# A change to a kernel

A Trainium2 kernel in raw Bass. Each change is traced through the code before it is run; then its result is given, and at the end why.

## The inputs

From the reference program:

~~~python
kernel_name = 'mk_gnn_ffn_d4_gnn_r32_0ce687'
~~~

The reference program's inputs, by name, type and shape:

~~~text
x: float32 [3125, 256]
src: int32 [53125]
dst: int32 [53125]
edge_type_8: int32 [53125]
edge_weight: float32 [53125]
node_type_4: int32 [3125]
L0_gnn_W: float32 [256, 256]
L0_gnn_b: float32 [256]
L0_ffn_gate_w: float32 [256, 16]
L0_ffn_gate_b: float32 [16]
L0_ffn_w1: float32 [16, 256, 512]
L0_ffn_b1: float32 [16, 512]
L0_ffn_w2: float32 [16, 512, 256]
L0_ffn_b2: float32 [16, 256]
L0_ffn_gamma: float32 [256]
L0_ffn_beta: float32 [256]
L1_gnn_W: float32 [256, 256]
L1_gnn_b: float32 [256]
L1_gnn_W1: float32 [256, 256]
L1_gnn_b1: float32 [256]
L1_gnn_W2: float32 [256, 256]
L1_gnn_b2: float32 [256]
L1_ffn_Wg: float32 [256, 8]
L1_ffn_bg: float32 [8]
L1_ffn_bias: float32 [8]
L1_ffn_W1: float32 [8, 256, 512]
L1_ffn_b1: float32 [8, 512]
L1_ffn_W2: float32 [8, 512, 256]
L1_ffn_b2: float32 [8, 256]
L2_gnn_Wk: float32 [4, 256, 256]
L2_gnn_bk: float32 [4, 256]
L2_gnn_Wq: float32 [4, 256, 256]
L2_gnn_bq: float32 [4, 256]
L2_gnn_Wv: float32 [4, 256, 256]
L2_gnn_bv: float32 [4, 256]
L2_gnn_Wa: float32 [4, 256, 256]
L2_gnn_ba: float32 [4, 256]
L2_gnn_rel_att: float32 [8, 8, 32, 32]
L2_gnn_rel_msg: float32 [8, 8, 32, 32]
L2_gnn_rel_pri: float32 [8, 8]
L2_gnn_skip: float32 [4]
L2_ffn_Wr: float32 [256, 8]
L2_ffn_br: float32 [8]
L2_ffn_W1: float32 [8, 256, 256]
L2_ffn_b1: float32 [8, 256]
L2_ffn_g1: float32 [8, 256]
L2_ffn_be1: float32 [8, 256]
L2_ffn_m1: float32 [8, 256]
L2_ffn_v1: float32 [8, 256]
L2_ffn_W2: float32 [8, 256, 256]
L2_ffn_b2: float32 [8, 256]
L2_ffn_g2: float32 [8, 256]
L2_ffn_be2: float32 [8, 256]
L2_ffn_m2: float32 [8, 256]
L2_ffn_v2: float32 [8, 256]
L2_ffn_Wo: float32 [8, 256, 256]
L2_ffn_bo: float32 [8, 256]
L3_gnn_W0: float32 [256, 256]
L3_gnn_as0: float32 [4, 64]
L3_gnn_ad0: float32 [4, 64]
L3_gnn_b0: float32 [256]
L3_gnn_W1: float32 [256, 256]
L3_gnn_as1: float32 [4, 64]
L3_gnn_ad1: float32 [4, 64]
L3_gnn_b1: float32 [256]
L3_gnn_W2: float32 [256, 256]
L3_gnn_as2: float32 [1, 256]
L3_gnn_ad2: float32 [1, 256]
L3_gnn_b2: float32 [256]
L3_ffn_W_gat: float32 [256, 16]
L3_ffn_att_src: float32 [4, 4]
L3_ffn_att_dst: float32 [4, 4]
L3_ffn_b_gat: float32 [16]
L3_ffn_ln_gamma: float32 [16]
L3_ffn_ln_beta: float32 [16]
L3_ffn_W1: float32 [4, 256, 512]
L3_ffn_b1: float32 [4, 512]
L3_ffn_W2: float32 [4, 512, 256]
L3_ffn_b2: float32 [4, 256]
L3_ffn_edge_index: int32 [2, 32768]
~~~

## The kernel

This version passes the check below. Parts that the changes do not touch are left out, as marked.

~~~python
from contextlib import ExitStack
import numpy as np
import concourse.bass as bass
from concourse import mybir
P = 128
N = 3125
D = 256
TILES = (N + P - 1) // P
NP = TILES * P
LAST = N - (TILES - 1) * P
KC = D // P
CHUNK = 512
# ... lines 13 to 15 left out
I32 = mybir.dt.int32
ALU = mybir.AluOpType
ACT = mybir.ActivationFunctionType
AX = mybir.AxisListType.X
LN_EPS = 1e-5
class Chain:
    def __init__(self, eng, sem, base=0):
        self.eng, self.sem, self.n = eng, sem, base
# ... lines 24 to 27 left out
    def mark(self, instruction):
        instruction.then_inc(self.sem, 1)
        self.n = self.n + 1
    def settle(self):
        self.eng.wait_ge(self.sem, self.n)
class Semaphores:
    MOST = 100
    def __init__(self):
        self.held, self.stack, self.kept = [], ExitStack(), ExitStack()
    def take(self, nc, ctx, stage, begins=True):
        if begins and len(self.held) > self.MOST:
            self.clear(nc)
        def sem(name, pool_dma=False):
            if pool_dma:
                return self.kept.enter_context(nc.semaphore(f"{stage}_{name}"))
            self.held.append(self.stack.enter_context(nc.semaphore(f"{stage}_{name}")))
            return self.held[-1]
# ... lines 45 to 49 left out
            def _(sp):
                at = 0
                for n in range(1, len(held) + 1):
                    if n == len(held) or held[n] != held[n - 1] + 1:
                        sp.sem_clear(range(held[at], held[n - 1] + 1))
                        at = n
# ... lines 56 to 60 left out
        self.nc, self.dram = nc, dram
        sb = lambda name, shape, dt=F32: ctx.enter_context(nc.sbuf_tensor(name, shape, dt))
# ... lines 63 to 67 left out
        self.ident = sb("identity", [P, P])
# ... lines 69 to 73 left out
def tools(nc, ctx, stage):
    sb = lambda name, shape, dt=F32: ctx.enter_context(nc.sbuf_tensor(f"{stage}_{name}", shape, dt))
    ps = lambda name, shape, dt=F32: ctx.enter_context(nc.psum_tensor(f"{stage}_{name}", shape, dt))
    sem = SEMAPHORES.take(nc, ctx, stage)
    return sb, ps, sem
def load_nodes(nc, st, stage, x):
    with ExitStack() as ctx:
        sb, ps, sem = tools(nc, ctx, stage)
# ... lines 82 to 84 left out
            def _(dve):
                nc.vector.memset(st.x[:, TILES - 1, :], 0.0).then_inc(cleared, 1)
                nc.vector.memset(st.ones_row[:, :], 1.0).then_inc(cleared, 1)
            @block.sync
            def _(sp):
                full = N - LAST
                sp.dma_start(st.x[:, 0:TILES - 1, :], x[0:full, :].rearrange("(t p) f -> p t f", p=P)).then_inc(loaded, 16)
                sp.wait_ge(cleared, 2)
                sp.dma_start(st.x[0:LAST, TILES - 1, :], x[full:N, :]).then_inc(loaded, 16)
                sp.wait_ge(loaded, 32)
            @block.gpsimd
            def _(pool):
                nc.gpsimd.memset(st.ident[:, :], 0.0).then_inc(ident_ready, 1)
                pool.wait_ge(ident_ready, 1)
                nc.gpsimd.affine_select(out=st.ident[:, :], in_=st.ident[:, :], compare_op=ALU.not_equal, fill=1.0,
                                        base=0, pattern=[[-1, P]], channel_multiplier=1).then_inc(ident_ready, 1)
                pool.wait_ge(ident_ready, 2)
def store_nodes(nc, st, stage, out):
    with ExitStack() as ctx:
        sb, ps, sem = tools(nc, ctx, stage)
        stored = sem("stored")
        with nc.Block() as block:
            @block.sync
            def _(sp):
                full = N - LAST
                sp.dma_start(out[0:full, :].rearrange("(t p) f -> p t f", p=P), st.x[:, 0:TILES - 1, :]).then_inc(stored, 16)
                sp.dma_start(out[full:N, :], st.x[0:LAST, TILES - 1, :]).then_inc(stored, 16)
                sp.wait_ge(stored, 32)
def norm_nodes(nc, st, stage, src, dst, transpose, scale=None):
    with ExitStack() as ctx:
        sb, ps, sem = tools(nc, ctx, stage)
# ... lines 116 to 119 left out
        turned = ps("turned", [P, 4, 4, P])
        chain, normed, transposed, copied = sem("chain"), sem("normed"), sem("transposed"), sem("copied")
# ... lines 122 to 166 left out
        sb, ps, sem = tools(nc, ctx, stage)
        turned = ps("turned", [P, 4, 4, P])
# ... lines 169 to 179 left out
            def _(act):
                for t in range(0, TILES, 2):
                    act.wait_ge(transposed, t + 1)
                    nc.scalar.copy(st.aT[:, :, t * P:(t + 1) * P], turned[:, t % 4, 0:KC, :]).then_inc(copied_by_act, 1)
            @block.vector
            def _(dve):
                for t in range(1, TILES, 2):
                    dve.wait_ge(transposed, t + 1)
                    nc.vector.tensor_copy(st.aT[:, :, t * P:(t + 1) * P], turned[:, t % 4, 0:KC, :]).then_inc(copied_by_dve, 1)
def linear_nodes(nc, st, stage, weight, bias, width, finish):
    with ExitStack() as ctx:
        sb, ps, sem = tools(nc, ctx, stage)
        w = sb("weight", [P, KC, width])
        b = sb("bias", [1, width]) if bias is not None else None
        acc = ps("acc", [P, 4, CHUNK])
        loaded, chain, multiplied, finished = sem("loaded"), sem("chain"), sem("multiplied"), sem("finished")
        extra = finish.prepare(nc, ctx, stage) if hasattr(finish, "prepare") else None
        with nc.Block() as block:
            @block.sync
            def _(sp):
                sp.dma_start(w[:, :, :], weight.rearrange("(c p) m -> p c m", p=P)).then_inc(loaded, 16)
                if b is not None:
                    sp.dma_start(b[0:1, :], bias.rearrange("(o m) -> o m", o=1)).then_inc(loaded, 16)
            @block.tensor
            def _(pe):
                pe.wait_ge(loaded, 16 if b is None else 32)
                for t in range(TILES):
                    if t >= 4:
                        pe.wait_ge(finished, t - 3)
                    for c in range(KC):
                        last = nc.tensor.matmul(acc[:, t % 4, 0:width], st.aT[:, c, t * P:(t + 1) * P], w[:, c, :],
                                                start=(c == 0), stop=(b is None and c == KC - 1))
                    if b is not None:
                        last = nc.tensor.matmul(acc[:, t % 4, 0:width], st.ones_row[0:1, 0:P], b[0:1, :],
                                                start=False, stop=True)
                    last.then_inc(multiplied, 1)
            @block.vector
            def _(dve):
                link = Chain(dve, chain)
                for t in range(TILES):
                    dve.wait_ge(multiplied, t + 1)
                    finish(nc, link, t, acc[:, t % 4, 0:width], extra).then_inc(finished, 1)
def route_top2(nc, link, v, experts, logits, gates):
    shape = [P, TILES, experts]
    wide = lambda a: a.unsqueeze(2).to_broadcast(shape)
    top1, top2, m, hot1, hot2, work, rank = v
    link(nc.vector.tensor_reduce(top1[:, :], logits[:, :, :], AX, ALU.max))
    source, top = logits, top1
    for hot in (hot1, hot2):
# ... lines 229 to 238 left out
class Experts:
    def __init__(self, experts, hidden, router, router_bias, layers, w_out, b_out, top2, func, norms=None, router_bias2=None):
        self.experts, self.hidden, self.router, self.router_bias = experts, hidden, router, router_bias
        self.layers, self.w_out, self.b_out, self.top2, self.func = layers, w_out, b_out, top2, func
        self.norms, self.router_bias2 = norms, router_bias2
def gate_nodes(nc, st, stage, ex, gates, given=None):
    E = ex.experts
    with ExitStack() as ctx:
        sb, ps, sem = tools(nc, ctx, stage)
# ... lines 248 to 252 left out
        v += [sb(n, [P, TILES, E]) for n in ("hot1", "hot2", "work", "rank")]
        ranks = sb("ranks", [P, E], I32)
        acc = ps("acc", [P, 512])
        acc3 = acc[:, 0:TILES * E].rearrange("p (t e) -> p t e", e=E)
        loaded, chain, multiplied, ranked, shifted, exped = (
            sem(n) for n in ("loaded", "chain", "multiplied", "ranked", "shifted", "exped"))
        biases = [] if given is not None else [ex.router_bias] + ([ex.router_bias2] if ex.router_bias2 is not None else [])
        with nc.Block() as block:
            @block.sync
            def _(sp):
                if given is not None:
                    return
                sp.dma_start(w[:, :, :], ex.router.rearrange("(c p) m -> p c m", p=P)).then_inc(loaded, 16)
                for k, bias in enumerate(biases):
                    sp.dma_start(b[0:1, k, :], bias.rearrange("(o m) -> o m", o=1)).then_inc(loaded, 16)
            @block.gpsimd
            def _(pool):
                nc.gpsimd.iota(ranks[:, :], pattern=[[-1, E]], base=E, channel_multiplier=0).then_inc(ranked, 1)
            @block.tensor
            def _(pe):
# ... lines 273 to 275 left out
                for t in range(TILES):
# ... lines 277 to 279 left out
                    for k in range(len(biases)):
                        last = nc.tensor.matmul(acc3[:, t, :], st.ones_row[0:1, 0:P], b[0:1, k, :],
                                                start=False, stop=(k == len(biases) - 1))
                last.then_inc(multiplied, 1)
            @block.scalar
            def _(act):
                act.wait_ge(shifted, 1)
                if ex.top2:
                    nc.scalar.activation(v[1][:, :], v[1][:, :], ACT.Exp).then_inc(exped, 1)
                else:
                    nc.scalar.activation(g[:, :, :], g[:, :, :], ACT.Exp).then_inc(exped, 1)
            @block.vector
            def _(dve):
                link = Chain(dve, chain)
                wide = lambda a: a.unsqueeze(2).to_broadcast([P, TILES, E])
                top1, top2, m, hot1, hot2, work, rank = v
                dve.wait_ge(ranked, 1)
                link(nc.vector.tensor_copy(rank[:, :, :], ranks[:, :].unsqueeze(1).to_broadcast([P, TILES, E])))
                if given is None:
                    dve.wait_ge(multiplied, 1)
                link(nc.vector.tensor_copy(logits[:, :, :], acc3 if given is None else given[:, :, :]))
# ... lines 301 to 312 stand in the diff
                    dve.wait_ge(exped, 1)
                    link(nc.vector.tensor_reduce(m[:, :], g[:, :, :], AX, ALU.add))
                    link(nc.vector.reciprocal(m[:, :], m[:, :]))
                    link(nc.vector.tensor_tensor(gates[:, :, :].rearrange("p e t -> p t e"), g[:, :, :], wide(m[:, :]), ALU.mult))
def mix_experts(nc, st, stage, ex, gates, acc):
    E, H = ex.experts, ex.hidden
    HC = H // P
    L = len(ex.layers)
    with ExitStack() as ctx:
        sb, ps, sem = tools(nc, ctx, stage)
        w_first = sb("w_first", [P, 2, KC, H])
        w_mid = sb("w_mid", [P, 2, HC, H]) if L == 2 else None
        w_last = sb("w_last", [P, 2, HC, D])
        b_hidden = sb("b_hidden", [P, 2, L, HC])
        bn = sb("bn", [P, L, 5, E, HC]) if ex.norms else None
        scale_all = sb("scale_all", [P, L, E, HC]) if ex.norms else None
# ... lines 329 to 331 left out
        b_last = sb("b_last", [E, D])
        gatesT = sb("gates_transposed", [E, NP])
        gate_now = sb("gate_now", [P, 2, TILES])
        hidden = sb("hidden", [P, 2, HC, CHUNK])
        hidden2 = sb("hidden2", [P, 2, HC, CHUNK]) if L == 2 else None
        pre = ps("pre", [P, 4, CHUNK])
        post = ps("post", [P, 4, CHUNK])
        loads = 2 + L + (1 if L == 2 else 0)
        weights_loaded = [sem(f"weights_loaded{k}") for k in range(2)]
        bias_loaded, pre_ready, pre_used, post_ready, post_used, chain, act_chain, turned, gate_copied, bn_ready = (
            sem(n) for n in ("bias_loaded", "pre_ready", "pre_used", "post_ready", "post_used", "chain",
# ... lines 343 to 345 left out
        with nc.Block() as block:
            @block.sync
            def _(sp):
                sp.dma_start(b_last[:, :], ex.b_out).then_inc(bias_loaded, 16)
# ... lines 350 to 353 left out
                with sp.Fori(0, E // 2) as i:
                    for k in range(2):
                        sp.wait_ge(post_ready, (i * 2 + k) * TILES + 1)
                        e = i * 2 + k
                        one = lambda a: a[bass.ds(e, 1)]
                        sp.dma_start(w_first[:, k, :, :], one(ex.layers[0][0]).rearrange("o (c p) h -> p (o c) h", p=P)).then_inc(weights_loaded[k], 16)
                        sp.dma_start(w_last[:, k, :, :], one(ex.w_out).rearrange("o (p j) d -> p (o j) d", p=P)).then_inc(weights_loaded[k], 16)
                        for l in range(L):
                            sp.dma_start(b_hidden[:, k, l, :], one(ex.layers[l][1]).rearrange("o (p j) -> p (o j)", p=P)).then_inc(weights_loaded[k], 16)
                        if L == 2:
                            sp.dma_start(w_mid[:, k, :, :], one(ex.layers[1][0]).rearrange("o (p j) h -> p (o j) h", p=P)).then_inc(weights_loaded[k], 16)
            @block.tensor
            def _(pe):
                for t in range(TILES):
                    if t >= 4:
                        pe.wait_ge(post_used, t - 3)
                    nc.tensor.transpose(post[0:E, t % 4, 0:P], gates[:, :, t], st.ident[:, :]).then_inc(turned, 1)
                pe.wait_ge(bias_loaded, 16)
                pe.wait_ge(post_used, TILES)
                for t in range(TILES):
                    if t >= 4:
                        pe.wait_ge(post_used, TILES + t - 3)
                    nc.tensor.matmul(post[:, t % 4, 0:D], gatesT[:, t * P:(t + 1) * P], b_last[:, :],
                                     start=True, stop=True).then_inc(post_ready, 1)
                pe.wait_ge(post_used, 2 * TILES)
                pre_per, post_per = L * HC * NC, TILES
                with pe.Fori(0, E // 2) as i:
                    for k in range(2):
# ... lines 382 to 384 left out
                        for q, (at, n) in enumerate(CHUNKS):
                            for l in range(L):
# ... lines 387 to 390 left out
                                for j in range(HC):
                                    pe.wait_ge(pre_used, e * pre_per + n_pre + 1)
                                    C = KC if l == 0 else HC
                                    for c in range(C):
                                        last = nc.tensor.matmul(pre[:, n_pre % 4, 0:n], w[:, k, c, j:H:HC], src(c),
                                                                start=(c == 0), stop=(c == C - 1))
                                    last.then_inc(pre_ready, 1)
# ... lines 398 to 400 left out
                            for t in range(at // P, (at + n) // P):
                                pe.wait_ge(post_used, e * post_per + 2 * TILES + (t - 3 if t >= 4 else 0))
                                o = t * P - at
                                for j in range(HC):
                                    last = nc.tensor.matmul(post[:, t % 4, 0:D], top[:, q % 2, j, o:o + P], w_last[:, k, j, :],
# ... lines 406 to 473 left out
        sb, ps, sem = tools(nc, ctx, stage)
        g, b = sb("gamma", [P, D]), sb("beta", [P, D])
        stats, moments, rstd = sb("stats", [P, TILES, 6]), sb("moments", [P, TILES, 2]), sb("rstd", [P, TILES])
        loaded, chain, moments_ready, rooted = sem("loaded"), sem("chain"), sem("moments_ready"), sem("rooted")
        with nc.Block() as block:
            @block.sync
            def _(sp):
                sp.dma_start(g[:, :], gamma.partition_broadcast(P)).then_inc(loaded, 16)
                sp.dma_start(b[:, :], beta.partition_broadcast(P)).then_inc(loaded, 16)
            @block.scalar
            def _(act):
                act.wait_ge(moments_ready, 1)
                nc.scalar.activation(rstd[:, :], rstd[:, :], ACT.Sqrt).then_inc(rooted, 1)
# ... lines 487 to 518 left out
        sb, ps, sem = tools(nc, ctx, stage)
# ... lines 520 to 547 left out
        loaded, chain, consts, iotas = sem("loaded"), sem("chain"), sem("consts"), sem("iotas")
# ... lines 549 to 558 left out
        tick = sem("tick")
# ... lines 560 to 711 left out
def build_masks(nc, st, stage, table, mask):
    view = table[0:NP * NP, :].rearrange("(c p d) o -> p c (d o)", p=P, d=NP)
    with ExitStack() as ctx:
        sb, ps, sem = tools(nc, ctx, stage)
# ... lines 716 to 718 left out
        turned = ps("turned", [P, 4, 512])
        loaded = [sem(f"loaded{k}") for k in range(3)]
        stored = [sem(f"stored{k}") for k in range(2)]
        transposed, compared, diagonal, const = sem("transposed"), sem("compared"), sem("diagonal"), sem("const")
        groups = [(c, min(4, TILES - c)) for c in range(0, TILES, 4)]
        G = len(groups)
# ... lines 725 to 768 left out
        sb, ps, sem = tools(nc, ctx, stage)
        positive = sb("positive", [P, TILES])
        chain, floored, rooted = sem("chain"), sem("floored"), sem("rooted")
# ... lines 772 to 784 left out
            def _(act):
                act.wait_ge(floored, 2)
                for a in (st.deg_in, st.deg_weight):
                    nc.scalar.activation(a[:, :], a[:, :], ACT.Sqrt).then_inc(rooted, 1)
# ... lines 789 to 791 left out
        sb, ps, sem = tools(nc, ctx, stage)
        block_in = sb("block_in", [P, 3, TILES, P])
        acc = ps("acc", [P, 2, 512])
        loaded = [sem(f"loaded{k}") for k in range(3)]
        multiplied, finished, chain = sem("multiplied"), sem("finished"), sem("chain")
# ... lines 797 to 841 left out
    def __init__(self, dst, own, factor, bias):
        self.dst, self.own, self.factor, self.bias = dst, own, factor, bias
# ... lines 844 to 857 left out
        sb, ps, sem = tools(nc, ctx, stage)
        squares = sb("squares", [P, TILES, D])
        length = sb("length", [P, TILES])
        chain, summed, rooted = sem("chain"), sem("summed"), sem("rooted")
# ... lines 862 to 874 left out
            def _(act):
                act.wait_ge(summed, 1)
                nc.scalar.activation(length[:, :], length[:, :], ACT.Sqrt).then_inc(rooted, 1)
# ... lines 878 to 897 left out
        flat = st.b_flat[:, 0:TILES * self.cols].rearrange("p (t c) -> p t c", c=self.cols)
        self.flat = flat
# ... lines 900 to 903 left out
def attention_values(nc, st, stage, att, weight, att_src, att_dst, scores):
    H, W = att.heads, att.width
    HW = H * W
    with ExitStack() as ctx:
        sb, ps, sem = tools(nc, ctx, stage)
# ... lines 909 to 911 left out
        acc = ps("acc", [P, 4, CHUNK])
        loaded, chain, folded, multiplied, finished = (sem(n) for n in ("loaded", "chain", "folded", "multiplied", "finished"))
        with nc.Block() as block:
            @block.sync
            def _(sp):
                sp.dma_start(w[:, :, 0:HW], weight.rearrange("(c p) m -> p c m", p=P)).then_inc(loaded, 16)
                for n, a in enumerate((att_src, att_dst)):
                    sp.dma_start(vectors[:, n, :], a.rearrange("h w -> (h w)").partition_broadcast(P)).then_inc(loaded, 16)
# ... lines 920 to 944 left out
    H = att.heads
    with ExitStack() as ctx:
        sb, ps, sem = tools(nc, ctx, stage)
        more = sb("rows", [P, 2, NP]) if H > 2 else None
# ... lines 949 to 952 left out
        turned = ps("turned", [P, 4, 512])
        loaded = [sem(f"loaded{k}") for k in range(3)]
        chain, transposed, copied, reduced = (sem(n) for n in ("chain", "transposed", "copied", "reduced"))
        with nc.Block() as block:
            @block.sync
            def _(sp):
                for t in range(TILES):
                    if t >= 3:
                        sp.wait_ge(reduced, (t - 2) * H)
                    sp.dma_start(mask_in[:, t % 3, :], mask[t * P:(t + 1) * P, :]).then_inc(loaded[t % 3], 16)
# ... lines 963 to 1002 left out
def attention_sums(nc, st, stage, att, table, scores, shifts, finish):
    H, G = att.heads, len(att.groups)
    view = table[0:NP * NP, :].rearrange("(r d) o -> r (d o)", d=NP)
    with ExitStack() as ctx:
        sb, ps, sem = tools(nc, ctx, stage)
        rows = sb("rows", [P, 2, H, CHUNK])
# ... lines 1009 to 1012 left out
        acc = ps("acc", [P, 4, 512])
        turned = ps("turned", [P, 2, 512])
        final = ps("final", [P, 2, 512])
        loaded = [sem(f"loaded{k}") for k in range(4)]
        chain, transposed, copied, exped, weighed, summed, drained, final_ready, finished = (
            sem(n) for n in ("chain", "transposed", "copied", "exped", "weighed", "summed", "drained", "final_ready", "finished"))
        used = sem("used")
# ... lines 1020 to 1123 left out
    def __init__(self, att, target, bias, add=False):
        self.att, self.target, self.bias, self.add = att, target, bias, add
# ... lines 1126 to 1136 left out
        H, W = self.att.heads, self.att.width
        bias, _, inverse, average = extra
# ... lines 1139 to 1151 left out
        sb, ps, sem = tools(nc, ctx, stage)
        chain, clipped, exped = sem("chain"), sem("clipped"), sem("exped")
# ... lines 1154 to 1166 left out
            def _(act):
                for n, t in enumerate(range(0, TILES, 5)):
                    act.wait_ge(clipped, n + 1)
                    nc.scalar.activation(st.b[:, t:t + 5, :], st.b[:, t:t + 5, :], ACT.Exp).then_inc(exped, 1)
def attend(nc, st, stage, att, table, mask, weight, att_src, att_dst, finish):
    with ExitStack() as ctx:
        sb, ps, sem = tools(nc, ctx, stage)
        scores = sb("scores", [P, TILES, 2, att.heads])
# ... lines 1175 to 1189 left out
TYPES, RELATIONS, HEADS = 4, 8, 8
# ... lines 1191 to 1196 left out
        sb, ps, sem = tools(nc, ctx, stage)
        w = sb("weight", [P, TYPES, KC, D])
        b = sb("bias", [1, TYPES, D])
        acc = ps("acc", [P, 2, TYPES, 512])
        loaded, chain, multiplied, finished = sem("loaded"), sem("chain"), sem("multiplied"), sem("finished")
        with nc.Block() as block:
            @block.sync
            def _(sp):
                for k in range(TYPES):
                    sp.dma_start(w[:, k, :, :], weight[k].rearrange("(c p) m -> p c m", p=P)).then_inc(loaded, 16)
                    sp.dma_start(b[0:1, k, :], bias[k:k + 1, :]).then_inc(loaded, 16)
# ... lines 1208 to 1237 left out
        sb, ps, sem = tools(nc, ctx, stage)
        kinds = sb("kinds", [P, TILES], I32)
        kinds_f = sb("kinds_f", [P, TILES])
        gate = sb("gate", [P, TYPES])
        cleared, loaded, chain, gated = sem("cleared"), sem("loaded"), sem("chain"), sem("gated")
# ... lines 1243 to 1252 left out
            def _(act):
                act.wait_ge(loaded, 48)
                nc.scalar.activation(gate[:, :], gate[:, :], ACT.Sigmoid).then_inc(gated, 1)
# ... lines 1256 to 1270 left out
        sb, ps, sem = tools(nc, ctx, stage)
        stored = sem("stored")
        with nc.Block() as block:
            @block.sync
            def _(sp):
                sp.dma_start(table.rearrange("(t p) f -> p t f", p=P), src[:, :, :]).then_inc(stored, 16)
                sp.wait_ge(stored, 16)
def relate_rows(nc, st, stage, relation, priority, table):
    with ExitStack() as ctx:
        sb, ps, sem = tools(nc, ctx, stage)
        blocks = sb("blocks", [P, KC, RELATIONS, P])
        pri = sb("pri", [P, RELATIONS, HEADS])
        rows = sb("rows", [P, 2, RELATIONS, D])
        acc = ps("acc", [P, 2, 4, 512])
        cleared, loaded, ready, chain, multiplied = (sem(n) for n in ("cleared", "loaded", "ready", "chain", "multiplied"))
        stored = [sem(f"stored{k}") for k in range(2)]
# ... lines 1287 to 1322 left out
            def _(act):
                for t in range(TILES):
                    if t >= 2:
                        act.wait_ge(stored[t % 2], 16 * (t // 2))
                    copy_half(act, nc.scalar.copy, copied[0], t, 0)
# ... lines 1328 to 1346 left out
        sb, ps, sem = tools(nc, ctx, stage)
        fill = sb("fill", [P, run])
        cleared, stored = sem("cleared"), sem("stored")
        with nc.Block() as block:
            @block.vector
            def _(dve):
                nc.vector.memset(fill[:, :], value).then_inc(cleared, 1)
# ... lines 1354 to 1366 left out
        sb, ps, sem = tools(nc, ctx, stage)
        raw = [sb(n, [P, cols + AHEAD], I32) for n in ("src_raw", "dst_raw", "kind_raw")]
        value = [sb(n, [P, cols + AHEAD]) for n in ("src_value", "dst_value", "kind_value")]
        cleared, loaded, chain = sem("cleared"), sem("loaded"), sem("chain")
        with nc.Block() as block:
            @block.sync
            def _(sp):
                sp.wait_ge(cleared, 3)
                for a, r in zip((src, dst, kind), raw):
                    sp.dma_start(r[0:full, 0:cols], a[0:full * cols].rearrange("(p c) -> p c", c=cols)).then_inc(loaded, 16)
                    if rest:
                        sp.dma_start(r[full:full + 1, 0:rest], a[full * cols:edges].rearrange("(o c) -> o c", o=1)).then_inc(loaded, 16)
# ... lines 1379 to 1392 left out
    RING = len(max_tables)
# ... lines 1394 to 1396 left out
        sb, ps, sem = tools(nc, ctx, stage)
# ... lines 1398 to 1401 left out
        index = sb("index", [P, RING, 3], I32)
# ... lines 1403 to 1538 left out
            def _(sp):
                for k, table in enumerate(max_tables):
                    sp.dma_start(part[:, k, :], view(table)).then_inc(loaded, 16)
                sp.wait_ge(chain, len(max_tables) - 1)
                sp.dma_start(view(max_tables[0]), part[:, 0, :]).then_inc(stored, 16)
                sp.wait_ge(stored, 16)
            @block.vector
            def _(dve):
                link = Chain(dve, chain)
                dve.wait_ge(loaded, 16 * len(max_tables))
                for k in range(1, len(max_tables)):
                    link(nc.vector.tensor_tensor(part[:, 0, :], part[:, 0, :], part[:, k, :], ALU.max))
# ... lines 1551 to 1669 left out
def average_segments(nc, st, stage, sum_tables, dst):
    view = [table[0:SEGMENTS, :].rearrange("(t p r) f -> t p r f", p=P, r=RELATIONS) for table in sum_tables]
    with ExitStack() as ctx:
# ... lines 1673 to 1679 left out
        chain, used = sem("chain"), sem("used")
        with nc.Block() as block:
            @block.sync
            def _(sp):
                for t in range(TILES):
                    if t >= 2:
                        sp.wait_ge(used, t - 1)
                    sp.dma_start(s[:, t % 2, :, :], view[0][t]).then_inc(loaded[t % 2], 16)
                    sp.dma_start(more[:, t % 2, :, :], view[1][t]).then_inc(loaded[t % 2], 16)
# ... lines 1689 to 1723 left out
def layer2_gnn(nc, st, d):
    dram = lambda name, rows, cols: nc.dram_tensor(name, (rows, cols), F32, kind="Internal").ap()
# ... lines 1726 to 1734 left out
    with ExitStack() as ctx:
        sb, ps, sem = tools(nc, ctx, "l2")
# ... lines 1737 to 1748 left out
        with ExitStack() as edges:
            own = lambda name, shape, dt=F32: edges.enter_context(nc.sbuf_tensor(f"l2_{name}", shape, dt))
            lists = own("lists", [P, cols + AHEAD, 3], I32)
            cells, scores = own("cells", [P, cols], I32), own("scores", [P, cols, HEADS])
# ... lines 1753 to 1760 left out
def score_experts(nc, st, stage, agg, gamma, beta, scores, heads, experts):
    W = heads * experts
    with ExitStack() as ctx:
        sb, ps, sem = tools(nc, ctx, stage)
# ... lines 1765 to 1768 left out
        with nc.Block() as block:
            @block.sync
            def _(sp):
                sp.dma_start(g[:, :], gamma.partition_broadcast(P)).then_inc(loaded, 16)
                sp.dma_start(b[:, :], beta.partition_broadcast(P)).then_inc(loaded, 16)
            @block.scalar
            def _(act):
                act.wait_ge(floored, 1)
                nc.scalar.activation(rstd[:, :], rstd[:, :], ACT.Sqrt).then_inc(rooted, 1)
            @block.vector
            def _(dve):
                link = Chain(dve, chain)
                by_node = lambda a: a[:, :].unsqueeze(2).to_broadcast([P, TILES, W])
                by_column = lambda a: a[:, :].unsqueeze(1).to_broadcast([P, TILES, W])
                v = agg[:, :, :]
                link(nc.vector.tensor_reduce(mean[:, :], v, AX, ALU.add))
                link(nc.vector.tensor_scalar(mean[:, :], mean[:, :], 1.0 / W, None, ALU.mult))
                link(nc.vector.tensor_tensor(v, v, by_node(mean), ALU.subtract))
                link(nc.vector.tensor_tensor(square[:, :, :], v, v, ALU.mult))
                link(nc.vector.tensor_reduce(rstd[:, :], square[:, :, :], AX, ALU.add))
                nc.vector.tensor_scalar(rstd[:, :], rstd[:, :], 1.0 / W, LN_EPS, ALU.mult, ALU.add).then_inc(floored, 1)
                dve.wait_ge(rooted, 1)
                link(nc.vector.reciprocal(rstd[:, :], rstd[:, :]))
                link(nc.vector.tensor_tensor(v, v, by_node(rstd), ALU.mult))
                dve.wait_ge(loaded, 32)
                link(nc.vector.tensor_tensor(v, v, by_column(g), ALU.mult))
# ... lines 1795 to 1816 stand in the diff
                 [(d["L2_ffn_W1"], d["L2_ffn_b1"]), (d["L2_ffn_W2"], d["L2_ffn_b2"])],
# ... lines 1818 to 1824 stand in the diff
    norm_nodes(nc, st, "f3_norm", st.x, st.a, True)
    att = Attention(st, heads, experts)
    with ExitStack() as ctx:
        sb, ps, sem = tools(nc, ctx, "f3")
        agg, scores = sb("agg", [P, TILES, heads * experts]), sb("expert_scores", [P, TILES, experts])
# ... lines 1830 to 1846 stand in the diff
        build_masks(nc, st, "mask", count_table, mask)
# ... lines 1848 to 1860 stand in the diff
    import numpy as _np
    import concourse.bacc as _bacc
    from concourse import mybir as _mybir
    from concourse.bass_utils import run_bass_kernel_spmd as _run
    nc = _bacc.Bacc("TRN2", target_bir_lowering=False, num_devices=1)
    arrays, d = {}, {}
    for name, value in inputs.items():
        a = _np.ascontiguousarray(value)
        arrays[f"in_{name}"] = a
        d[name] = nc.dram_tensor(f"in_{name}", a.shape, _mybir.dt.from_np(a.dtype), kind="ExternalInput").ap()
    out = nc.dram_tensor("out_nodes", inputs["x"].shape, _mybir.dt.float32, kind="ExternalOutput").ap()
# ... lines 1872 to 1874 stand in the diff
~~~

## The check

Each version is built for the chip and then run in the instruction-level simulator with its race detector on. The run must end, and the outputs must be finite and agree with the reference within bounds. A version can fail by a data race, a semaphore race, a deadlock, NaN or inf, wrong values, a read of memory that it has not written, or a refusal by the build. The simulator fills memory that was never written with NaN and refuses most reads of bytes that still belong to an earlier tile. The race detector takes semaphore waits and drains, with what follows from them, as order. Queue order serves between TensorE's matmuls and transposes, except in the row-tile case below; on another engine it does not order a compute instruction's write after an earlier compute instruction's read, whatever the distance. It also counts as data races, when nothing orders them, two engines on one PSUM bank and 32-partition quadrant, reads included; two matmuls from different row tiles of one tiling mode into one bank and quadrant; and two Pool instructions in which different Q7 cores both read or both write the same 16 partitions, the cores being counted from each operand's start partition. A wait on an engine's compute instruction covers its earlier compute instructions. Most reads of SBUF or PSUM bytes last written under another tensor's name are refused, padding included.

## Change 1, to the kernel above

~~~diff
--- before.py
+++ after.py
@@ -301,12 +301,12 @@
                 if ex.top2:
                     route_top2(nc, link, v, E, logits, g)
                     nc.vector.tensor_copy(m[:, :], m[:, :]).then_inc(shifted, 1)
+                    link.mark(nc.vector.tensor_copy(gates.hot[:, 0, :, :], hot1[:, :, :]))
+                    link.mark(nc.vector.tensor_copy(gates.hot[:, 1, :, :], hot2[:, :, :]))
                     dve.wait_ge(exped, 1)
                     link(nc.vector.tensor_scalar(m[:, :], top2[:, :], 1.0, None, ALU.add))
-                    link(nc.vector.reciprocal(m[:, :], m[:, :]))
-                    link(nc.vector.tensor_tensor(hot2[:, :, :], hot2[:, :, :], wide(top2[:, :]), ALU.mult))
-                    link(nc.vector.tensor_tensor(hot1[:, :, :], hot1[:, :, :], hot2[:, :, :], ALU.add))
-                    link(nc.vector.tensor_tensor(gates[:, :, :].rearrange("p e t -> p t e"), hot1[:, :, :], wide(m[:, :]), ALU.mult))
+                    link(nc.vector.reciprocal(gates.gate[:, 0, :], m[:, :]))
+                    link(nc.vector.tensor_tensor(gates.gate[:, 1, :], gates.gate[:, 0, :], top2[:, :], ALU.mult))
                 else:
                     link(nc.vector.tensor_reduce(m[:, :], logits[:, :, :], AX, ALU.max))
                     nc.vector.tensor_tensor(g[:, :, :], logits[:, :, :], wide(m[:, :]), ALU.subtract).then_inc(shifted, 1)
@@ -1795,22 +1795,22 @@
                 link(nc.vector.tensor_tensor(v, v, by_column(b), ALU.add))
                 link(nc.vector.tensor_reduce(scores[:, :, :], agg[:, :, :].rearrange("p t (h e) -> p t e h", h=heads), AX, ALU.add))
                 link(nc.vector.tensor_scalar(scores[:, :, :], scores[:, :, :], 1.0 / heads, None, ALU.mult))
-def mixture(nc, st, stage, ex, acc, given=None):
+def mixture(nc, st, stage, ex, acc):
     with ExitStack() as ctx:
         gates = ctx.enter_context(nc.sbuf_tensor(f"{stage}_gates", [P, ex.experts, TILES], F32))
-        gate_nodes(nc, st, stage + "_gate", ex, gates, given)
+        gate_nodes(nc, st, stage + "_gate", ex, gates)
         mix_experts(nc, st, stage + "_mix", ex, gates, acc)
-def layer0_ffn(nc, st, d):
+def layer0_ffn(nc, st, d, slots):
     ex = Experts(16, 512, d["L0_ffn_gate_w"], d["L0_ffn_gate_b"], [(d["L0_ffn_w1"], d["L0_ffn_b1"])],
                  d["L0_ffn_w2"], d["L0_ffn_b2"], True, ACT.Relu)
     norm_nodes(nc, st, "f0_norm", st.x, st.a, True)
-    mixture(nc, st, "f0", ex, st.a)
+    best_two(nc, st, "f0", ex, *slots, st.a)
     norm_add(nc, st, "f0_add", d["L0_ffn_gamma"], d["L0_ffn_beta"])
-def layer1_ffn(nc, st, d):
+def layer1_ffn(nc, st, d, slots):
     ex = Experts(8, 512, d["L1_ffn_Wg"], d["L1_ffn_bg"], [(d["L1_ffn_W1"], d["L1_ffn_b1"])],
                  d["L1_ffn_W2"], d["L1_ffn_b2"], True, ACT.Relu, router_bias2=d["L1_ffn_bias"])
     norm_nodes(nc, st, "f1_norm", st.x, st.a, True)
-    mixture(nc, st, "f1", ex, st.x)
+    best_two(nc, st, "f1", ex, *slots, st.x)
 def layer2_ffn(nc, st, d):
     norms = [[d[f"L2_ffn_{a}{l}"] for a in ("g", "be", "m", "v")] for l in (1, 2)]
     ex = Experts(8, 256, d["L2_ffn_Wr"], d["L2_ffn_br"],
@@ -1818,7 +1818,7 @@
                  d["L2_ffn_Wo"], d["L2_ffn_bo"], False, ACT.Relu, norms=norms)
     norm_nodes(nc, st, "f2_norm", st.x, st.a, True)
     mixture(nc, st, "f2", ex, st.x)
-def layer3_ffn(nc, st, d, table, mask):
+def layer3_ffn(nc, st, d, table, mask, slots):
     heads, experts = d["L3_ffn_att_src"].shape
     ex = Experts(experts, 512, None, None, [(d["L3_ffn_W1"], d["L3_ffn_b1"])],
                  d["L3_ffn_W2"], d["L3_ffn_b2"], True, ACT.Gelu)
@@ -1830,17 +1830,18 @@
         attend(nc, st, "f3a", att, table, mask, d["L3_ffn_W_gat"], d["L3_ffn_att_src"], d["L3_ffn_att_dst"],
                Averaged(att, agg, d["L3_ffn_b_gat"]))
         score_experts(nc, st, "f3_scores", agg, d["L3_ffn_ln_gamma"], d["L3_ffn_ln_beta"], scores, heads, experts)
-        transpose_nodes(nc, st, "f3_turn", st.a)
-        mixture(nc, st, "f3", ex, st.x, given=scores)
+        best_two(nc, st, "f3", ex, *slots, st.x, given=scores)
 def network(nc, d, out):
     SEMAPHORES.__init__()
     with ExitStack() as ctx:
         dram = lambda name, shape, dt=F32: nc.dram_tensor(name, shape, dt, kind="Internal").ap()
         count_table, weight_table, count_table2 = (dram(n, (CELLS, 1)) for n in ("edge_counts", "edge_weights", "edge_counts2"))
         mask, mask2 = dram("edge_mask", (NP, NP), BF16), dram("edge_mask2", (NP, NP), BF16)
+        slots = dram("slot_rows", ((WINDOWS + RING3) * P, D)), dram("slot_outs", (WINDOWS * P, D))
         st = State(nc, ctx, d)
         load_nodes(nc, st, "load", d["x"])
         fill_tables(nc, "clear", [count_table, weight_table, count_table2], 0.0, 10)
+        fill_tables(nc, "clear_slots", slots[:1], 0.0, RING3)
         pairs = d["L3_ffn_edge_index"]
         build_tables(nc, st, "build", d["src"], d["dst"], d["edge_weight"], pairs[0, :], pairs[1, :],
                      count_table, weight_table, count_table2)
@@ -1848,13 +1849,13 @@
         build_masks(nc, st, "mask2", count_table2, mask2)
         degree_factors(nc, st, "factors")
         layer0_gnn(nc, st, d, count_table)
-        layer0_ffn(nc, st, d)
+        layer0_ffn(nc, st, d, slots)
         layer1_gnn(nc, st, d, weight_table)
-        layer1_ffn(nc, st, d)
+        layer1_ffn(nc, st, d, slots)
         layer2_gnn(nc, st, d)
         layer2_ffn(nc, st, d)
         layer3_gnn(nc, st, d, count_table, mask)
-        layer3_ffn(nc, st, d, count_table2, mask2)
+        layer3_ffn(nc, st, d, count_table2, mask2, slots)
         store_nodes(nc, st, "store", out)
         SEMAPHORES.clear(nc)
 def kernel(**inputs):
@@ -1872,3 +1873,257 @@
     network(nc, d, out)
     r = _run(nc, [arrays], core_ids=[0])
     return r.results[0]["out_nodes"]
+RING3 = 3
+windows_of = lambda experts: -(-((2 * TILES * P + experts * (P - 1)) // P) // RING3) * RING3
+WINDOWS = windows_of(16)
+class Picks:
+    def __init__(self, nc, ctx, stage, experts):
+        sb = lambda name, shape, dt=F32: ctx.enter_context(nc.sbuf_tensor(f"{stage}_{name}", shape, dt))
+        self.windows = windows_of(experts)
+        self.hot = sb("hot", [P, 2, TILES, experts])
+        self.gate = sb("gate", [P, 2, TILES])
+        self.place = sb("place", [P, 2, TILES], I32)
+        self.owners = sb("owners", [P, self.windows + 2, 2])
+def number_slots(nc, st, stage, ex, picks):
+    E, W = ex.experts, picks.windows + 2
+    TE = TILES * E
+    with ExitStack() as ctx:
+        sb, ps, sem = tools(nc, ctx, stage)
+        both = sb("both", [P, TILES, E])
+        before = sb("before", [P, P])
+        ones = sb("ones", [P, P])
+        numbers_i, numbers = sb("numbers_i", [P, W], I32), sb("numbers", [P, W])
+        lane_i, lane = sb("lane_i", [P, 1], I32), sb("lane", [P, 1])
+        starts = sb("starts", [P, TILES + 1, E])
+        beyond = sb("beyond", [P, E, TILES])
+        used = sb("used", [P, E])
+        first = sb("first", [P, E + 1])
+        rank = sb("rank", [P, TILES, E])
+        slot = sb("slot", [P, 2, TILES])
+        passed = sb("passed", [P, W, E])
+        ranks, totals = ps("ranks", [P, 512]), ps("totals", [P, 512])
+        consts, chain, summed, counted = sem("consts"), sem("chain"), sem("summed"), sem("counted")
+        with nc.Block() as block:
+            @block.gpsimd
+            def _(pool):
+                nc.gpsimd.iota(numbers_i[:, :], pattern=[[1, W]], base=0, channel_multiplier=0).then_inc(consts, 1)
+                nc.gpsimd.iota(lane_i[:, :], pattern=[[0, 1]], base=0, channel_multiplier=1).then_inc(consts, 1)
+                nc.gpsimd.memset(ones[:, :], 1.0).then_inc(consts, 1)
+                nc.gpsimd.memset(before[:, :], 1.0).then_inc(consts, 1)
+                pool.wait_ge(consts, 4)
+                nc.gpsimd.affine_select(out=before[:, :], in_=before[:, :], compare_op=ALU.is_gt, fill=0.0, base=0,
+                                        pattern=[[1, P]], channel_multiplier=-1).then_inc(consts, 1)
+            @block.tensor
+            def _(pe):
+                pe.wait_ge(consts, 5)
+                pe.wait_ge(counted, 1)
+                flat = both[:, :, :].rearrange("p t e -> p (t e)")
+                nc.tensor.matmul(ranks[:, 0:TE], before[:, :], flat, start=True, stop=True).then_inc(summed, 1)
+                nc.tensor.matmul(totals[:, 0:TE], ones[:, :], flat, start=True, stop=True).then_inc(summed, 1)
+            @block.vector
+            def _(dve):
+                link = Chain(dve, chain)
+                nc.vector.tensor_tensor(both[:, :, :], picks.hot[:, 0, :, :], picks.hot[:, 1, :, :], ALU.add).then_inc(counted, 1)
+                link.mark(nc.vector.memset(starts[:, 0, :], 0.0))
+                link.mark(nc.vector.memset(first[:, 0:1], 0.0))
+                dve.wait_ge(consts, 5)
+                link.mark(nc.vector.tensor_copy(numbers[:, :], numbers_i[:, :]))
+                link.mark(nc.vector.tensor_copy(lane[:, :], lane_i[:, :]))
+                link.settle()
+                dve.wait_ge(summed, 2)
+                for t in range(TILES):
+                    link(nc.vector.tensor_tensor(starts[:, t + 1, :], starts[:, t, :], totals[:, t * E:(t + 1) * E], ALU.add))
+                link(nc.vector.tensor_scalar(beyond[:, 0, :], numbers[:, 0:TILES], float(P), None, ALU.mult))
+                for e in range(E - 1, -1, -1):
+                    link(nc.vector.tensor_scalar(beyond[:, e, :], beyond[:, 0, :], starts[:, TILES, e:e + 1], None, ALU.is_lt))
+                link(nc.vector.tensor_reduce(used[:, :], beyond[:, :, :], AX, ALU.add))
+                for e in range(E):
+                    link(nc.vector.tensor_tensor(first[:, e + 1:e + 2], first[:, e:e + 1], used[:, e:e + 1], ALU.add))
+                link(nc.vector.tensor_tensor(rank[:, :, :], starts[:, 0:TILES, :], ranks[:, 0:TE].rearrange("p (t e) -> p t e", e=E), ALU.add))
+                link(nc.vector.tensor_scalar(used[:, :], first[:, 0:E], float(P), None, ALU.mult))
+                link(nc.vector.tensor_tensor(rank[:, :, :], rank[:, :, :], used[:, :].unsqueeze(1).to_broadcast([P, TILES, E]), ALU.add))
+                for j in range(2):
+                    link(nc.vector.tensor_tensor(both[:, :, :], picks.hot[:, j, :, :], rank[:, :, :], ALU.mult))
+                    link(nc.vector.tensor_reduce(slot[:, j, :], both[:, :, :], AX, ALU.add))
+                link(nc.vector.tensor_copy(picks.place[:, :, :], slot[:, :, :]))
+                link(nc.vector.tensor_copy(passed[:, :, :], first[:, 1:E + 1].unsqueeze(1).to_broadcast([P, W, E])))
+                link(nc.vector.tensor_tensor(passed[:, :, :], passed[:, :, :], numbers[:, :].unsqueeze(2).to_broadcast([P, W, E]), ALU.is_le))
+                link(nc.vector.tensor_reduce(numbers[:, :], passed[:, :, :], AX, ALU.add))
+                link(nc.vector.tensor_scalar(picks.owners[:, :, 1], numbers[:, :], float(E - 1), None, ALU.min))
+                link(nc.vector.tensor_scalar(picks.owners[:, :, 0], picks.owners[:, :, 1], float(P), lane[:, 0:1], ALU.mult, ALU.add))
+def send_nodes(nc, st, stage, picks, slot_rows):
+    with ExitStack() as ctx:
+        sb, ps, sem = tools(nc, ctx, stage)
+        sent = sem("sent", pool_dma=True)
+        with nc.Block() as block:
+            @block.gpsimd
+            def _(pool):
+                for t in range(TILES):
+                    for j in range(2):
+                        pool.indirect_dma_start(out=slot_rows, out_offset=bass.IndirectOffsetOnAxis(ap=picks.place[:, j, t:t + 1], axis=0),
+                                                in_=st.a[:, t, :], in_offset=None).then_inc(sent, 16)
+                pool.wait_ge(sent, 16 * 2 * TILES)
+def expert_windows(nc, st, stage, ex, picks, slot_rows, slot_outs):
+    H = ex.hidden
+    HC = H // P
+    W = picks.windows
+    first_rows = ex.layers[0][0].rearrange("e (p c) h -> (e p) (c h)", c=KC)
+    last_rows = ex.w_out.rearrange("e (p j) d -> (e p) (j d)", j=HC)
+    bias_rows = ex.layers[0][1].rearrange("e (p j) -> (e p) j", j=HC)
+    with ExitStack() as ctx:
+        sb, ps, sem = tools(nc, ctx, stage)
+        index = sb("index", [P, RING3, 2], I32)
+        w_first = sb("w_first", [P, RING3, KC, H])
+        w_last = sb("w_last", [P, RING3, HC, D])
+        b_first = sb("b_first", [P, RING3, HC])
+        b_last = sb("b_last", [P, RING3, D])
+        rows = sb("rows", [P, RING3, D])
+        rowsT = sb("rows_transposed", [P, RING3, KC, P])
+        hidden = sb("hidden", [P, RING3, HC, P])
+        y = sb("y", [P, RING3, D])
+        turned = ps("turned", [P, 512])
+        pre = ps("pre", [P, RING3, 512])
+        post = ps("post", [P, RING3, 512])
+        listed, tick, rows_turned, turned_out, pre_ready, hidden_ready, post_ready, y_ready = (
+            sem(n) for n in ("listed", "tick", "rows_turned", "turned_out", "pre_ready", "hidden_ready", "post_ready", "y_ready"))
+        rows_loaded = [sem(f"rows_loaded{k}") for k in range(RING3)]
+        stored = [sem(f"stored{k}") for k in range(RING3)]
+        fetched = [sem(f"fetched{k}", pool_dma=True) for k in range(RING3)]
+        window = lambda table, w: table[bass.ds(w * P, P), :]
+        with nc.Block() as block:
+            @block.sync
+            def _(sp):
+                for k in range(RING3):
+                    sp.sem_inc(stored[k], 16)
+                    sp.dma_start(rows[:, k, :], slot_rows[k * P:(k + 1) * P, :]).then_inc(rows_loaded[k], 16)
+                with sp.Fori(0, W // RING3) as i:
+                    for k in range(RING3):
+                        w = i * RING3 + k
+                        sp.wait_ge(rows_turned, w + 1)
+                        sp.dma_start(rows[:, k, :], window(slot_rows, w + 3)).then_inc(rows_loaded[k], 16)
+                        sp.wait_ge(y_ready, w + 4)
+                        sp.dma_start(window(slot_outs, w), y[:, k, :]).then_inc(stored[k], 16)
+                for k in range(RING3):
+                    sp.wait_ge(rows_loaded[k], 16 * (W // RING3 + 1))
+                    sp.wait_ge(stored[k], 16 * (W // RING3 + 1))
+            @block.gpsimd
+            def _(pool):
+                def fetch(k):
+                    for out, table, n in ((w_first[:, k, :, :].rearrange("p c h -> p (c h)"), first_rows, 0),
+                                          (b_first[:, k, :], bias_rows, 0),
+                                          (w_last[:, k, :, :].rearrange("p j d -> p (j d)"), last_rows, 0),
+                                          (b_last[:, k, :], ex.b_out, 1)):
+                        pool.indirect_dma_start(out=out, out_offset=None, in_=table,
+                                                in_offset=bass.IndirectOffsetOnAxis(ap=index[:, k, n:n + 1], axis=0)).then_inc(fetched[k], 16)
+                for k in range(2):
+                    pool.wait_ge(listed, k + 1)
+                    fetch(k)
+                with pool.Fori(0, W // RING3) as i:
+                    for k in range(RING3):
+                        w = i * RING3 + k
+                        pool.wait_ge(listed, w + 3)
+                        pool.wait_ge(y_ready, w + 3)
+                        pool.sem_inc(tick, 1)
+                        fetch((k + 2) % RING3)
+                for k in range(RING3):
+                    pool.wait_ge(fetched[k], 64 * (W // RING3 + (k < 2)))
+            @block.tensor
+            def _(pe):
+                def turn(w, k, round):
+                    pe.wait_ge(rows_loaded[k], round * 16 + 16)
+                    pe.wait_ge(turned_out, w + 1)
+                    for c in range(KC):
+                        last = nc.tensor.transpose(turned[:, c * P:(c + 1) * P], rows[:, k, c:D:KC], st.ident[:, :])
+                    last.then_inc(rows_turned, 1)
+                def first_layer(w, k, round):
+                    pe.wait_ge(turned_out, w + 2)
+                    pe.wait_ge(fetched[k], round * 64 + 64)
+                    for j in range(HC):
+                        for c in range(KC):
+                            last = nc.tensor.matmul(pre[:, k, j * P:(j + 1) * P], w_first[:, k, c, j:H:HC], rowsT[:, k, c, :],
+                                                    start=(c == 0), stop=(c == KC - 1))
+                    last.then_inc(pre_ready, 1)
+                turn(0, 0, 0)
+                turn(1, 1, 0)
+                first_layer(0, 0, 0)
+                with pe.Fori(0, W // RING3) as i:
+                    for k in range(RING3):
+                        w = i * RING3 + k
+                        first_layer(w + 1, (k + 1) % RING3, i + (k + 1) // RING3)
+                        turn(w + 2, (k + 2) % RING3, i + (k + 2) // RING3)
+                        pe.wait_ge(hidden_ready, w + 1)
+                        pe.wait_ge(y_ready, w + 1)
+                        for j in range(HC):
+                            last = nc.tensor.matmul(post[:, k, 0:D], hidden[:, k, j, :], w_last[:, k, j, :],
+                                                    start=(j == 0), stop=(j == HC - 1))
+                        last.then_inc(post_ready, 1)
+            @block.scalar
+            def _(act):
+                def put_index(w, k):
+                    nc.scalar.copy(index[:, k, :], picks.owners[:, bass.ds(w, 1), :].rearrange("p o n -> p (o n)")).then_inc(listed, 1)
+                def activate(w, k):
+                    act.wait_ge(pre_ready, w + 2)
+                    act.wait_ge(post_ready, w + 1)
+                    for j in range(HC):
+                        last = nc.scalar.activation(hidden[:, k, j, :], pre[:, k, j * P:(j + 1) * P], ex.func, bias=b_first[:, k, j:j + 1])
+                    last.then_inc(hidden_ready, 1)
+                for k in range(2):
+                    put_index(k, k)
+                act.sem_inc(pre_ready, 1)
+                act.sem_inc(post_ready, 3)
+                activate(0, 0)
+                with act.Fori(0, W // RING3) as i:
+                    for k in range(RING3):
+                        w = i * RING3 + k
+                        put_index(w + 2, (k + 2) % RING3)
+                        activate(w + 1, (k + 1) % RING3)
+            @block.vector
+            def _(dve):
+                def take_turned(w, k):
+                    dve.wait_ge(rows_turned, w + 1)
+                    nc.vector.tensor_copy(rowsT[:, k, :, :].rearrange("p c n -> p (c n)"), turned[:, 0:D]).then_inc(turned_out, 1)
+                dve.sem_inc(turned_out, 1)
+                dve.sem_inc(y_ready, 3)
+                take_turned(0, 0)
+                take_turned(1, 1)
+                with dve.Fori(0, W // RING3) as i:
+                    for k in range(RING3):
+                        w = i * RING3 + k
+                        dve.wait_ge(pre_ready, w + 1)
+                        take_turned(w + 2, (k + 2) % RING3)
+                        dve.wait_ge(post_ready, w + 4)
+                        dve.wait_ge(stored[k], i * 16 + 16)
+                        nc.vector.tensor_tensor(y[:, k, :], post[:, k, 0:D], b_last[:, k, :], ALU.add).then_inc(y_ready, 1)
+def collect_nodes(nc, st, stage, picks, slot_outs, acc):
+    RING = 4
+    with ExitStack() as ctx:
+        sb, ps, sem = tools(nc, ctx, stage)
+        got = sb("got", [P, RING, 2, D])
+        gathered = [sem(f"gathered{k}", pool_dma=True) for k in range(RING)]
+        chain, used = sem("chain"), sem("used")
+        with nc.Block() as block:
+            @block.gpsimd
+            def _(pool):
+                for t in range(TILES):
+                    if t >= RING:
+                        pool.wait_ge(used, t - RING + 1)
+                    for j in range(2):
+                        pool.indirect_dma_start(out=got[:, t % RING, j, :], out_offset=None, in_=slot_outs,
+                                                in_offset=bass.IndirectOffsetOnAxis(ap=picks.place[:, j, t:t + 1], axis=0)).then_inc(gathered[t % RING], 16)
+            @block.vector
+            def _(dve):
+                link = Chain(dve, chain)
+                for t in range(TILES):
+                    dve.wait_ge(gathered[t % RING], 32 * (t // RING + 1))
+                    link(nc.vector.scalar_tensor_tensor(out=acc[:, t, :], in0=got[:, t % RING, 0, :], scalar=picks.gate[:, 0, t:t + 1],
+                                                        in1=acc[:, t, :], op0=ALU.mult, op1=ALU.add))
+                    nc.vector.scalar_tensor_tensor(out=acc[:, t, :], in0=got[:, t % RING, 1, :], scalar=picks.gate[:, 1, t:t + 1],
+                                                   in1=acc[:, t, :], op0=ALU.mult, op1=ALU.add).then_inc(used, 1)
+def best_two(nc, st, stage, ex, slot_rows, slot_outs, acc, given=None):
+    with ExitStack() as ctx:
+        picks = Picks(nc, ctx, stage, ex.experts)
+        gate_nodes(nc, st, stage + "_gate", ex, picks, given)
+        number_slots(nc, st, stage + "_number", ex, picks)
+        send_nodes(nc, st, stage + "_send", picks, slot_rows)
+        expert_windows(nc, st, stage + "_experts", ex, picks, slot_rows, slot_outs)
+        collect_nodes(nc, st, stage + "_collect", picks, slot_outs, acc)
~~~

### Trace

1. Diff in order.
- `gate_nodes`, top-2 branch: writes `gates.hot` (2 planes) and `gates.gate` instead of the dense gates.
- `mixture` loses `given`. Layers 0, 1 and 3 call `best_two`, and layer 3 drops `transpose_nodes`.
- `network`: DRAM `slot_rows` and `slot_outs`, with `fill_tables` over the first.
- New: `Picks`, `number_slots` (2 PSUM tensors; `consts`, `chain`, `summed`, `counted`), `send_nodes` (`sent`), `expert_windows` (rings of 3, 7 banks, 17 semaphores) and `collect_nodes` (ring of 4).

2. Gates. The two hot copies use `link.mark`, and later `link` calls wait for the chain. `m` is rewritten only after `wait_ge(exped, 1)`, and ACT waits on `shifted` before that, so the earlier `m` copy is covered. Values: gate0 = 1/(1+top2), gate1 = gate0·top2, which equals the removed algebra. `Picks` holds about 3200 + 200 + 200 + 544 bytes at 16 experts. Names such as `f0_hot` and `f0_gate` do not collide with `f0_gate_*`.

3. Sizes. windows_of(16): (6400 + 2032)//128 = 65, rounded up to 66. For 8 experts: 7416//128 = 57, already a multiple of 3. Can the windows overflow? The sum of ceil(n_e/128) is at most floor(8432/128) = 65. `slot_rows` has 69 windows, and the highest load is w+3 = 68. `owners` has 68 entries, and the highest read is w+2 = 67. Both fit.

4. Numbering. `before[k,m]` stays 1 where m−k > 0, so the matmul counts lower partitions. TE = 400 columns fits one bank, and each PSUM tensor has its own. `beyond` counts t with 128t < total, at most 25 because a node picks an expert once. Its e loop runs downward, so row 0 is overwritten last. Slots are distinct, hence each scatter has unique indices. Is `both` overwritten while PE reads it? DVE passes `wait_ge(summed, 2)` first. Pool's `consts` ≥ 4 can be met only by its four preceding increments; the fifth follows.

5. Initialisation. Empty slots inside a window are read by `rows`, so who writes them? `fill_tables(nc, "clear_slots", slots[:1], 0.0, RING3)` does, under the same DRAM name; its addressing body is left out. `slot_outs` is written for every window (66, 57 or 54), and places fall inside those. Padding nodes carry rows of `st.a`, whose last tile was cleared at load.

6. `send_nodes`. Fifty scatters to disjoint rows, with a wait of 800 = 16·50, the full total. `st.a` is the normalised input; layer 3 used to transpose that same buffer. Only `collect_nodes` changes it, later.

7. Layouts in `expert_windows`. The first weight puts feature 2p+c on partition p, matching `rows[:, k, c:D:KC]`. Hidden unit 4p+j matches `j:H:HC`, the bias and the last weight. Banks: `turned` 1, `pre` 3, `post` 3. The four j groups in one `pre` bank run one after another; a later start clears bits, not finished data, as the Trainium skill's PSUM page says.

8. Rows and `turned`. turn(0) needs `turned_out` ≥ 1 (the seed); turn(1) needs 2, after take 0. SP reloads slot k after `rows_turned` ≥ w+1. At w=65, turn(67) wants `rows_loaded[1]` ≥ 22·16+16 = 368, the initial load plus 22; the load of window 67 was issued in trip 64. `rowsT` slot of w+2 was used by w−1. DVE's `pre_ready` ≥ w+1 with seed 1 means w first layers are done, including w−1.

9. Weights and index. Fetch w+2 reuses the slot of w−1. `y_ready` ≥ w+3 with seed 3 means y(w−1) is done, so weights and `b_last` are free. Does ACT overwrite `index` under a DMA? put_index(w+2) follows activate(w), whose wait proves first_layer(w−1), which waited the full 64 for that fetch. Trip 30 rewrites slot 2 after fetch 29 is done. Totals: slots 0 and 1 get 23 fetches and slot 2 gets 22, as the final waits say.

10. `pre`, `hidden`, `post`, `y`. first_layer(w+1) reuses the bank of w−2, and PE already waited `hidden_ready` ≥ w. activate(v) waits `post_ready` ≥ v+1 with seed 3, so second(v−3) is done. PE waits `y_ready` ≥ w+1, so y(w−3) has released the post bank. DVE waits `stored[k]` ≥ 16i+16: seed at i=0, the previous store at i=1. y(w) waits `post_ready` ≥ w+4, which is PE's increment w+1.

11. Deadlock. In trip w, PE needs take_turned(w+1) from DVE trip w−1, fetch w+1 (which needs y(w−2)) and activate(w), which needs first_layer(w). DVE takes w+2 after PE turns it, before the second layer. At w=0 the seeds open every wait; at w=65 ACT's activate(66) wants `pre_ready` ≥ 68 = 1+67. All advance.

12. Seeds placed on ACT. `post_ready`: PE's first increment needs `hidden_ready` ≥ 1, after the seed, so it is ordered. `pre_ready`: `act.sem_inc(pre_ready, 1)` follows put_index(1), while PE's first_layer(0) depends only on put_index(0) through the fetch. So DVE's wait ≥ 1 could on paper be met by either. Does that undo protection? Without the seed, value w+1 means still more PE work, so nothing is lost. ACT's own waits follow its seed. The order of these two increments remains the least settled point; all 4 first fetches lie between them in practice.

13. `collect_nodes`. Tile 4 waits `used` ≥ 1 before refilling slot 0. DVE waits 32(t//4+1), the full count of both gathers. The second accumulate follows a `link` wait on the first.

14. Space and semaphores. The window stage takes about 42 KiB (12+12+3+3+3+6+3 plus small), no larger than the replaced stage's weights, hidden ring and transposed gates. Kept semaphores grow by 3·8 = 24 while held ones are cleared past 100; the existing kept total is in left-out lines.

15. Weighing. Every ring reuse closes with exact counts. The riskiest new access is `index` rewritten by ACT beside Pool's gathers, closed by `pe.wait_ge(fetched[k], round * 64 + 64)` through `pre_ready`. The residual risk is a semaphore race on the `pre_ready` seed. The forecast is a pass.

Verdict before the run: it passes the check (chance of passing: 68 in 100).

### Result

The version failed with a semaphore race.

~~~text
SemaphoreRace: PE (I-5744) increments semaphore 196:f0_experts_pre_ready from 1 to 2 and is not ordered after DVE (I-5929)'s wait for it >= 1, which can be met by Activation (I-5846) (incremented it to 1) and also by this update: on hardware the wait may pass after either.
~~~

## Trying a fix

Step 12 names this order: 1 to 2 is PE's `first_layer(0)`, >= 1 is DVE's trip-0 wait, and Activation's update is the seed. Its dismissal considers data only. Seeding from PE puts the counted increment before PE's uncounted one; the other seeds already are.

~~~diff
--- before.py
+++ after.py
@@ -2044,4 +2044,5 @@
                                                     start=(c == 0), stop=(c == KC - 1))
                     last.then_inc(pre_ready, 1)
+                pe.sem_inc(pre_ready, 1)
                 turn(0, 0, 0)
                 turn(1, 1, 0)
@@ -2070,5 +2071,4 @@
                 for k in range(2):
                     put_index(k, k)
-                act.sem_inc(pre_ready, 1)
                 act.sem_inc(post_ready, 3)
                 activate(0, 0)
~~~

Every `pre_ready` increment now comes from PE, so the update to 2 follows the seed that DVE's wait counts. Totals and thresholds are unchanged, and the seed waits for nothing, so no deadlock is added. The remaining risk lies in what the early stop hid: later loop trips, `collect_nodes`, the other layers and the kept semaphores, whose total rests on left-out lines. The printed counts close, so a pass is likely. Chance of passing: 85 in 100.

The patched version passed the check.

The run confirms that moving the `pre_ready` seed from ACT to PE ends the race and that no second fault followed; the patched version was not run on a chip. The patch cures the fault: PE's program order now puts the seed first. It adds no wait and gives up no printed part of the change. The cause's "considers data only" is too strong: step 12 also leans on timing, "in practice".

## Why change 1 failed

For a wait for at least a count, an increment that it did not count is safe when it is ordered after the wait, or after the increments that the wait counted. PE's first one was ordered after neither. This is the check's rule for semaphores, applied whether or not data is lost. The ring, its seeds and these waits are new with the change. The `post_ready` seed may stay on ACT, because PE's first increment there follows `hidden_ready`.

By the code, only the checker objects. Before the patch, every PE increment of `pre_ready` counts a finished `first_layer`. If PE came before the seed, a given value would stand for one more finished layer, never fewer. At w = 0 no earlier reader of `rowsT` slot 2 exists. ACT's own waits follow its seed. The move satisfies the check's rule rather than preventing corruption.

The trace in hindsight. Step 12 went wrong. It found the exact pair and that the wait "could on paper be met by either". It then asked whether protection was lost, which is a question about data, while the stated check fails any semaphore race. "All 4 first fetches lie between them in practice" is timing, not order. The printed `pool.wait_ge(listed, k + 1)` and the order of ACT's calls already showed that no wait joins seed and increment, so step 15's "residual risk" was a fault met in the first trip.

Step 5's "whose last tile was cleared at load" is false of `st.a`: `load_nodes` clears `st.x[:, TILES - 1, :]`, and `st.a` gets its rows from `norm_nodes`, whose body is left out. The patched version's pass shows that no unwritten memory was read there. The counts of steps 9 and 11, recounted, hold: 23, 23 and 22 fetches, and 68 = 1 + 67. Step 11's "At w=0 the seeds open every wait" is too broad: `hidden_ready` and `fetched` have no seed, and PE's waits on them are met by activate(0) and the first fetches. Its conclusion that all advance is not harmed, and the patched version ran to its end.

To carry over. When a ring is primed with `sem_inc`, check for each wait on that semaphore that every increment it does not count is ordered after that wait or after the increments it counts. Judge it by the checker's rule, separately from whether data would be harmed.
